# A change to a kernel

A Trainium2 kernel in raw Bass. Each change is traced through the code before it is run; then its result is given, and at the end why.

## The inputs

The reference program's inputs, by name, type and shape:

~~~text
x: float32 [3125, 256]
src: int32 [100000]
dst: int32 [100000]
edge_attr_64: float32 [100000, 64]
edge_type_16: int32 [100000]
edge_weight1: float32 [100000, 1]
L0_gnn_W1: float32 [320, 256]
L0_gnn_b1: float32 [256]
L0_gnn_W2: float32 [256, 256]
L0_gnn_b2: float32 [256]
L0_gnn_Wg: float32 [320, 256]
L0_gnn_bg: float32 [256]
L0_gnn_gamma: float32 [256]
L0_gnn_beta: float32 [256]
L0_mix_W_qk: float32 [2, 256, 256]
L0_mix_b_qk: float32 [2, 256]
L0_mix_W_v: float32 [256, 256]
L0_mix_b_v: float32 [256]
L0_mix_gamma: float32 [256]
L0_mix_beta: float32 [256]
L0_ffn_router_w: float32 [8, 256]
L0_ffn_w1: float32 [8, 256, 256]
L0_ffn_b1: float32 [8, 256]
L0_ffn_w2: float32 [8, 256, 256]
L0_ffn_b2: float32 [8, 256]
L1_gnn_weight: float32 [16, 256, 256]
L1_mix_Wq: float32 [256, 256]
L1_mix_Wkv: float32 [512, 256]
L1_mix_Wproj: float32 [256, 256]
L1_mix_bproj: float32 [256]
L1_ffn_W_gat: float32 [256, 16]
L1_ffn_att_src: float32 [4, 4]
L1_ffn_att_dst: float32 [4, 4]
L1_ffn_b_gat: float32 [16]
L1_ffn_ln_gamma: float32 [16]
L1_ffn_ln_beta: float32 [16]
L1_ffn_W1: float32 [4, 256, 512]
L1_ffn_b1: float32 [4, 512]
L1_ffn_W2: float32 [4, 512, 256]
L1_ffn_b2: float32 [4, 256]
L1_ffn_edge_index: int32 [2, 65536]
~~~

## The kernel

This version passes the check below. Parts that the changes do not touch are left out, as marked.

~~~python
import concourse.bass as bass
from concourse import mybir
from contextlib import ExitStack
F32, F32R, I32 = mybir.dt.float32, mybir.dt.float32r, mybir.dt.int32
ALU, ACT = mybir.AluOpType, mybir.ActivationFunctionType
AX = mybir.AxisListType
NODES, D, EDGES, DE = 3125, 256, 100000, 64
TP = 125
NT = NODES // TP
GROUP = 5
KB = D // 128
HALVES = ((0, 313), (313, 312))
GC = GROUP * TP
ET = 128
SUP = 4
ES = ET * SUP
NSUP = -(-EDGES // ES)
NET = NSUP * SUP
RELS, HEADS, HD = 16, 8, 32
WIN = 64
FAR_WIN = 512
# ... lines 22 to 24 left out
E0, E1 = 8, 4
F1 = 2 * D
GE, GSUP = 65536, 65536 // (128 * 4)
GH = 4
# ... lines 29 to 31 left out
class Chain:
    def __init__(self, eng, sem, base=0):
        self.eng, self.sem, self.base, self.n = eng, sem, base, 0
    def __call__(self, ins):
        self.n += 1
        ins.then_inc(self.sem, 1)
        self.eng.wait_ge(self.sem, self.base + self.n)
def bc(ap, dim, n):
    a = ap.unsqueeze(dim)
    shape = list(a.shape)
    shape[dim] = n
    return a.broadcast_to(shape)
# ... lines 44 to 46 left out
class Core:
    def __init__(self, nc, ctx, ins, out):
        self.nc, self.ctx, self.i, self.out = nc, ctx, ins, out
        self.live = []
        self.X = self.sb("X", [TP, NT, D])
        self.C = self.sb("C", [TP, NT, D])
        self.CT = self.sb("CT", [128, KB, NODES])
        self.big = self.sb("big", [128, 21504])
        self.ident = self.sb("ident", [128, 128])
        self.same_head = self.sb("same_head", [128, 128])
        self.mix = self.sb("mix", [128, KB, D])
# ... lines 58 to 63 stand in the diff
        self.kv = self.big[0:TP, 0:NT * 514].rearrange("p (t n) -> p t n", t=NT)
        self.sq = self.big[0:TP, 0:NT * D].rearrange("p (t n) -> p t n", t=NT)
        self.wt = self.big[:, 12864:12864 + 8192].rearrange("p (b n) -> p b n", b=KB)
        self.ready = nc.alloc_semaphore("constants_ready")
        self.psum = ctx.enter_context(nc.psum_tensor("psum", [128, 8, 512], F32))
        self.ps = [self.psum[:, i, :] for i in range(8)]
        self.table0 = nc.dram_tensor("table0", (NODES, 2 * D), F32, kind="Internal").ap()
        self.table1 = nc.dram_tensor("table1", (NODES * RELS, D), F32, kind="Internal").ap()
# ... lines 72 to 77 stand in the diff
        self.live.append(self.nc.alloc_semaphore(name))
        return self.live[-1]
# ... lines 80 to 83 left out
    def fence(self, eng):
        eng.wait_ge(self.ready, 1)
def stage_constants(c):
    nc = c.nc
    made, x_in = c.sem("const_steps"), c.sem("x_loaded")
    with nc.Block() as block:
# ... lines 90 to 95 left out
        def _(pool):
            step = Chain(pool, made)
            step(pool.memset(c.ident[:, :], 0.0))
            step(pool.affine_select(out=c.ident[:, :], in_=c.ident[:, :], compare_op=ALU.not_equal, fill=1.0,
                                    base=0, pattern=[[-1, 128]], channel_multiplier=1))
# ... lines 101 to 106 stand in the diff
                step(pool.memset(c.same_head[h * HD:(h + 1) * HD, h * HD:(h + 1) * HD], 1.0))
            pool.sem_inc(c.ready, 1)
# ... lines 109 to 120 left out
        do(do.eng.scalar_tensor_tensor(out=self.var, in0=self.gap, scalar=D / 4.0, in1=self.var, op0=ALU.mult, op1=ALU.add))
# ... lines 122 to 124 left out
        return do.eng.scalar_tensor_tensor(out=self.shift, in0=self.mean, scalar=-1.0, in1=self.rstd, op0=ALU.mult,
                                           op1=ALU.mult)
def stage_norm(c, tag, groups, keep):
    nc = c.nc
    ctx = ExitStack()
    with ctx:
# ... lines 131 to 137 left out
        rows = c.sb(tag + "rows", [TP, 2, max(width // 2, 1)], ctx=ctx)
        loads = [(g["w"], g["w_in"]) for g in groups] + [(g["bias"], g["bias_in"]) for g in groups if g["bias"] is not None]
# ... lines 140 to 146 left out
        w_in, dve_step = c.sem(tag + "w_in"), c.sem(tag + "dve_step")
        var_ready, std_ready, c_ready = c.sem(tag + "var"), c.sem(tag + "std"), c.sem(tag + "c_ready")
        staged, kept = c.sem(tag + "staged"), c.sem(tag + "kept")
        turned, unturned = c.sem(tag + "turned"), c.sem(tag + "unturned")
# ... lines 151 to 154 left out
        begun = c.sem(tag + "begun_storing")
# ... lines 156 to 169 left out
        def evac(eng, k, u, mine):
            t = k * GROUP + u
            col = 0
            for i, g in enumerate(groups):
                n = g["n"]
                if who[i][0] == mine:
# ... lines 176 to 190 left out
                    elif g["bias"] is not None:
                        ins = eng.tensor_tensor(dst, src, g["bias"], ALU.add)
# ... lines 193 to 296 left out
class Attention:
# ... lines 298 to 303 left out
        def sb(name, shape):
            return c.sb(tag + name, shape, ctx=ctx)
# ... lines 306 to 308 left out
        self.inv, self.at = sb("inv", [128, KB, N]), sb("at", [128, KB, N])
        self.loaded, self.q_in, self.low_ready, self.exp_ready, self.q_ready = (
            c.sem(tag + n) for n in ("loaded", "q_in", "low", "exp", "q_ready"))
        self.ctx_ready, self.at_ready, self.out_ready, self.halfway, self.added, self.part = (
            c.sem(tag + n) for n in ("ctx", "at", "out", "halfway", "added", "part"))
# ... lines 314 to 319 left out
        c, (h0, n), i = self.c, HALVES[h], g * 2 + h
# ... lines 321 to 347 left out
    def on_vector(self, dve, step, g, h, before):
        c, (h0, n), i = self.c, HALVES[h], g * 2 + h
        col = g * GC + h0
        low, q, inv, at = (a[:, :, 0:n] for a in (self.low, self.q, self.inv, self.at))
# ... lines 352 to 361 left out
        elif step in ("invert0", "invert1"):
# ... lines 363 to 368 left out
        else:
            dve.wait_ge(self.out_ready, i + 1)
            before()
            for b in range(KB):
                cols = c.agg[:, b, bass.ds(col, n)]
                c.fence(dve)
                ins = dve.scalar_tensor_tensor(out=cols, in0=c.ps[b][:, 0:n], scalar=self.bp[:, b:b + 1], in1=cols,
# ... lines 376 to 388 left out
        def sb(name, shape, dt=F32):
            return c.sb(tag + name, shape, dt, ctx=ctx)
        base_i, base_f = sb("base_i", [128, NSUP], I32), sb("base_f", [128, NSUP])
        src_i, rel = sb("src_i", [128, NET], I32), sb("rel", [128, NET])
        dst_i, neg = sb("dst_i", [128, NET], I32), sb("neg", [128, NET])
        far, far_i, most = sb("far", [1, 1]), sb("far_i", [1, 1], I32), sb("most", [128, 1])
        idx = sb("idx", [128, 2, SUP], I32)
        G = c.big[:, KB * AGGW:KB * AGGW + 2 * SUP * W].rearrange("p (j q w) -> p j q w", j=2, q=SUP)
        near_hot = sb("near_hot", [128, 2, WIN])
# ... lines 398 to 403 left out
        loads = [(base_i[:, :], c.i["dst_base"]), (src_i[:, :], c.i["src_t"]), (dst_i[:, :], c.i["dst_t"])]
# ... lines 405 to 415 left out
        loaded, prep, maxed, turned, flag, zeroed, first_done, cut = (
            c.sem(tag + n) for n in ("loaded", "prep", "maxed", "max_turned", "flag", "zeroed", "first_done", "cut"))
# ... lines 418 to 494 left out
            def step(k, u):
                for ahead, part in ((1, turn), (-2, total), (0, core), (3, edge_part)):
                    a = at(k, u + ahead)
                    if a:
                        part(a)
            loop(step)(pe)
        def act_pass(act, s, p):
            def step(k, u):
                a = at(k, u + 1)
                if not a:
                    return
                k, u, i, sp_, j, q = a
                act.wait_ge(s["z_turned"], p * NET + i + 3)
                act.wait_ge(s["core_ready"], p * NET + i + 1)
                act.activation(hT_hi[:, u % 2, :, :].rearrange("p b n -> p (b n)"),
                               c.ps[2 + u % 2][:, 0:KB * 128], ACT.Relu).then_inc(s["h_rounded"], 1)
                act.wait_ge(s["zs_ready"], p * NET + i + 2 * SUP + 1)
                act.wait_ge(s["msg_ready"], p * NET + i + 1)
                act.activation(gate[:, u % 2, :], Z[:, u % 2, D:2 * D], ACT.Sigmoid).then_inc(s["gate_ready"], 1)
                if q == SUP - 1 and not (isinstance(k, int) and sp_ + 2 >= NSUP):
                    rounded(sp_ + 2, j, k + 1)
# ... lines 516 to 523 left out
            def indices(sup, j):
                c.fence(dve)
                dve.tensor_copy(idx[:, j, :], src_i[:, bass.ds(sup * SUP, SUP)]).then_inc(s["idx_ready"], 1)
# ... lines 527 to 574 left out
            def step(k, u):
                for ahead, part in ((-1, message), (2, whole_row), (-1, hot), (1, hidden_lo)):
                    a = at(k, u + ahead)
                    if a:
                        part(a)
                a = at(k, u)
                if a and a[5] == SUP - 1 and not (isinstance(a[0], int) and a[3] + 2 >= NSUP):
                    attr_lo(a[3] + 2, a[4])
                a = at(k, u - 3)
                if a and a[5] == SUP - 1:
                    add_window(a)
# ... lines 586 to 613 left out
                    dve.sem_inc(s["h_ready"], 2)
# ... lines 615 to 669 left out
def stage_relations(c, tag):
    nc = c.nc
    ctx = ExitStack()
    RING = 4
    BODY = RING * SUP
    NB = NET // BODY
    HOTS = 2
    assert NB * BODY == NET and RING % 2 == 0
    with ctx:
        def sb(name, shape, dt=F32):
            return c.sb(tag + name, shape, dt, ctx=ctx)
        base_i, base_f = sb("base_i", [128, NSUP], I32), sb("base_f", [128, NSUP])
        src_i, rel = sb("src_i", [128, NET], I32), sb("rel", [128, NET])
        dst_i, neg = sb("dst_i", [128, NET], I32), sb("neg", [128, NET])
        type_i, norm = sb("type_i", [128, NET], I32), sb("norm", [128, NET])
        far, far_i, most = sb("far", [1, 1]), sb("far_i", [1, 1], I32), sb("most", [128, 1])
        idx = sb("idx", [128, RING, SUP], I32)
# ... lines 687 to 690 left out
        near_hot = sb("near_hot", [128, HOTS, SUP, WIN])
# ... lines 692 to 695 left out
        loads = [(base_i[:, :], c.i["dst_base"]), (src_i[:, :], c.i["src_t"]), (dst_i[:, :], c.i["dst_t"]),
                 (type_i[:, :], c.i["type_t"]), (norm[:, :], c.i["norm_t"])]
        attention = Attention(c, tag + "t_", ctx)
        loaded, prep, maxed, turned, flag, zeroed, first_done = (
            c.sem(tag + n) for n in ("loaded", "prep", "maxed", "max_turned", "flag", "zeroed", "first_done"))
# ... lines 701 to 762 left out
            def step(k, v, beside=None):
                a = at(k, v)
                if a:
                    total(a, beside)
# ... lines 767 to 771 left out
            def indices(sup, j):
                c.fence(dve)
                dve.tensor_copy(idx[:, j, :], src_i[:, bass.ds(sup * SUP, SUP)]).then_inc(s["idx_ready"], 1)
# ... lines 775 to 784 left out
                dve.tensor_tensor(made, made, bc(norm[:, at_sup], 2, width), ALU.mult).then_inc(s["hot_ready"], 1)
# ... lines 786 to 797 left out
            def step(k, v, beside=None):
                a = at(k, v + 1)
                if a:
                    hots(a)
                if beside:
                    for q in range(SUP // 2):
                        beside(q)
                a = at(k, v - 1)
                if a:
                    add_window(a)
                if beside:
                    for q in range(SUP // 2, SUP):
                        beside(q)
# ... lines 811 to 886 left out
        def sb(name, shape, dt=F32):
            return c.sb(tag + name, shape, dt, ctx=ctx)
# ... lines 889 to 897 left out
        top_ready, turned, diag_ready, spread = (c.sem(tag + n) for n in ("top", "turned", "diag", "spread"))
# ... lines 899 to 1022 left out
        folded, staged, turned, unturned, step_ready, var_ready, std_ready, loaded = (
            c.sem(tag + n) for n in ("folded", "staged", "turned", "unturned", "step", "var", "std", "loaded"))
# ... lines 1025 to 1103 left out
        self.hot = [c.sb(tag + f"hot{i}", [TP, NT, n], ctx=ctx) for i in range(2)]
# ... lines 1105 to 1148 left out
def stage_experts(c, tag, n_exp, F, out):
    nc = c.nc
    ctx = ExitStack()
    FB = F // 128
    NG = NT // GROUP
    UNITS = 2 * NG
    H = len(HALVES) * FB
    with ctx:
        def sb(name, shape, dt=F32):
            return c.sb(tag + name, shape, dt, ctx=ctx)
        w1, w2 = sb("w1", [128, 2, KB, F]), sb("w2", [128, 2, FB, D])
        b1, b2 = sb("b1", [128, 2, FB]), sb("b2", [TP, 2, D])
        tmp = sb("tmp", [TP, 2, D])
        hid = c.big[:, 0:2 * FB * GC].rearrange("p (j f n) -> p j f n", j=2, f=FB)
        w_in = [c.sem(tag + f"w_in{j}") for j in range(2)]
        h_psum, h_ready, y_psum, y_half, y_added = (c.sem(tag + n) for n in ("h_psum", "h_ready", "y_psum", "y_half", "y_added"))
        n_body = n_exp // 2
        with nc.Block() as block:
# ... lines 1167 to 1224 left out
            def _(act):
                act.sem_inc(h_ready, 4)
                with act.Fori(0, n_body) as b:
                    for v in range(UNITS):
# ... lines 1229 to 1231 left out
                        for h0, cols in HALVES:
                            for f in range(FB):
                                act.wait_ge(h_psum, (b * UNITS + v) * H + n + 1)
                                act.activation(hid[:, v % 2, f, h0:h0 + cols], c.ps[n % 4][:, 0:cols], ACT.Gelu,
                                               bias=b1[:, j, f:f + 1]).then_inc(h_ready, 1)
# ... lines 1237 to 1268 left out
def stage_router_and_experts(c, tag, F):
    nc = c.nc
    ctx = ExitStack()
    CH = GH + GH * E1
    BODY = 2 * SUP
    NB = GSUP // 2
    ROW_SLOTS = 4
# ... lines 1276 to 1278 left out
    with ctx:
        def sb(name, shape, dt=F32):
            return c.sb(tag + name, shape, dt, ctx=ctx)
        def heads(ap):
            return ap.rearrange("p t (h e) -> p t h e", h=GH)
        rows_s, rows_d = sb("rows_s", [TP, NT, CH]), sb("rows_d", [TP, NT, 2 * GH])
        att = sb("att", [TP, 5, GH * E1])
        t16, agg = sb("t16", [TP, NT, 16]), sb("agg", [TP, NT, 16])
        ends, ends_t, ends_d, ends_all = sb("ends", [TP, 2 * GH]), sb("ends_t", [2 * GH, 1]), sb("ends_d", [2 * GH, 2 * GH]), sb("ends_all", [TP, 2 * GH])
        low, high, mid = sb("low", [TP, NT, GH]), sb("high", [TP, NT, GH]), sb("mid", [TP, NT, GH])
# ... lines 1289 to 1299 stand in the diff
        H = len(HALVES) * FB
        SLOTS = (0, 1, 0, 1, 2)
        STEPS = 6
# ... lines 1303 to 1313 stand in the diff
        def leaky(do, dve, out, x):
            do(dve.scalar_tensor_tensor(out=out, in0=x, scalar=0.2, in1=x, op0=ALU.mult, op1=ALU.max))
        with nc.Block() as block:
            @block.sync
            def _(sp):
                for dst, src in loads:
                    sp.dma_start(dst, src).then_inc(loaded, 16)
                sp.wait_ge(tables, 1)
# ... lines 1322 to 1328 stand in the diff
                do = Chain(dve, steps)
                for n, out in ((0, a_src), (1, a_dst)):
# ... lines 1331 to 1347 left out
                do(dve.tensor_tensor(ends[:, 0:GH], ends_all[:, 0:GH], ends_all[:, GH:2 * GH], ALU.add))
                do(dve.tensor_reduce(far[:, 0:1], ends[0:1, 0:GH], AX.X, ALU.max))
# ... lines 1350 to 1362 stand in the diff
            def _(pe):
                pe.wait_ge(ends_ready, 1)
                pe.transpose(c.ps[0][0:2 * GH, 0:TP], ends[:, :], c.ident[0:TP, 0:TP]).then_inc(turned, 1)
# ... lines 1366 to 1372 stand in the diff
                        n = p * GSUP + k * ROW_SLOTS + j
                        pool.wait_ge(s["idx_ready"], n + 1)
                        pool.wait_ge(s["R_ready"], n + 1)
                        pool.sem_inc(s["begun"], 1)
                        for q in range(SUP):
                            pool.indirect_dma_start(S[:, j, q, :], None, c.gsrc,
                                                    bass.IndirectOffsetOnAxis(idx[:, j, 0, q:q + 1], 0)).then_inc(
# ... lines 1380 to 1383 left out
            def dve_pass(dve, p, turn, g):
                def indices(k, j):
                    c.fence(dve)
                    dve.tensor_copy(idx[:, j, 0, :], src_i[:, bass.ds((k * ROW_SLOTS + j) * SUP, SUP)]).then_inc(s["idx_half"], 1)
                    c.fence(dve)
                    dve.tensor_copy(idx[:, j, 1, :], dst_i[:, bass.ds((k * ROW_SLOTS + j) * SUP, SUP)]).then_inc(s["idx_ready"], 1)
# ... lines 1390 to 1408 stand in the diff
                    dve.wait_ge(s["spread_ready"], n * SUP + 1)
                    dve.tensor_copy(R[:, j % 2, :, 0:GH], w[:, j % 2, :, :]).then_inc(s["R_half"], 1)
                    dve.tensor_tensor(R[:, j % 2, :, GH:CH].rearrange("p q (h e) -> p q h e", h=GH),
                                      S[:, j, :, GH:CH].rearrange("p q (h e) -> p q h e", h=GH),
                                      bc(w[:, j % 2, :, :], 3, E1), ALU.mult).then_inc(s["R_ready"], 1)
                def hots(k, j):
                    for q in range(SUP):
                        i = p * GSUP * SUP + (k * ROW_SLOTS + j) * SUP + q
                        at = (k * ROW_SLOTS + j) * SUP + q
                        dve.wait_ge(s["tile_used"], i + 1)
                        if q == 0:
# ... lines 1420 to 1429 stand in the diff
                    weighted(k, j)
                    if not last:
                        indices(k + 1, j)
                    if not (last and j == ROW_SLOTS - 1):
                        logits(*((k, j + 1) if j + 1 < ROW_SLOTS else (k + 1, 0)))
                    hots(k, j)
# ... lines 1436 to 1443 left out
            def pe_pass(pe, p):
                def body(k, first, last):
                    for u in range(BODY):
# ... lines 1447 to 1465 stand in the diff
            with eng.If(more > 0):
                work(eng)
        with nc.Block() as block:
# ... lines 1469 to 1483 left out
                            pool.sem_inc(s["begun"], 1)
# ... lines 1485 to 1489 left out
                    pe.sem_inc(s["tile_used"], 2)
# ... lines 1491 to 1495 left out
            def _(dve):
                def work(dve):
# ... lines 1498 to 1505 left out
                    dve.sem_inc(s["R_ready"], ROW_SLOTS)
                    dve.sem_inc(s["spread_ready"], 1)
# ... lines 1508 to 1513 left out
                        dve.wait_ge(s["tile_used"], (p + 1) * GSUP * SUP + 2)
# ... lines 1515 to 1532 left out
                    do = Chain(dve, step, ROUNDS * PER + first.n)
# ... lines 1534 to 1542 stand in the diff
        w1_in, w2_in, zeroed, h_psum, h_ready, y_psum, y_kept, Y_in = (
            c.sem(tag + n) for n in ("w1_in", "w2_in", "zeroed", "h_psum", "h_ready", "y_psum", "y_kept", "Y_in"))
# ... lines 1545 to 1573 left out
        def sp_experts(sp):
            load_w1(sp, 0)
            load_w2(sp, 0)
            def expert(e, more):
                for g in range(NG):
# ... lines 1579 to 1586 left out
                    for a, b in ROWS:
                        c.fence(sp)
                        sp.dma_start(c.experts[bass.ds(e, 1), g * GC:(g + 1) * GC].rearrange("a (t p) d -> p (a t) d", p=TP)[a:b],
                                     y[a:b, SLOTS[g], :, :]).then_inc(y_stored[SLOTS[g]], 16)
            with sp.Fori(0, E1 - 1) as e:
                expert(e, True)
            expert(E1 - 1, False)
            for j in range(3):
                sp.wait_ge(y_stored[j], 32 * (E1 * USES[j] + 1))
            for e in range(E1):
                for a, b in ROWS:
                    sp.dma_start(Y[e][a:b, :, :], c.experts[e].rearrange("(t p) d -> p t d", p=TP)[a:b]).then_inc(Y_in, 16)
        def pe_experts(pe):
            def hidden(e, g, n):
                f, h = h_list[n]
                h0, cols = HALVES[h]
                if g == 0 and n == 0:
                    pe.wait_ge(w1_in, (e + 1) * 32)
                pe.wait_ge(h_ready, (e * NG + g) * H + n + 1)
                for kb in range(KB):
                    last = pe.matmul(c.ps[n % 4][:, 0:cols], w1[:, kb, f * 128:(f + 1) * 128],
                                     c.CT[:, kb, g * GC + h0:g * GC + h0 + cols], start=(kb == 0), stop=(kb == KB - 1))
                last.then_inc(h_psum, 1)
            def output(e, g, q):
                if q == 0:
# ... lines 1612 to 1619 stand in the diff
                                     stop=(f == FB - 1))
                last.then_inc(y_psum, 1)
            def do_step(n, e, g, step):
                work = []
                if e is not None:
                    ahead, q = pieces(step)
                    if after(e, g):
# ... lines 1627 to 1645 stand in the diff
                f, h = h_list[n]
                h0, cols = HALVES[h]
                if g == 0 and n == 0:
                    act.wait_ge(w1_in, (e + 1) * 32)
                if n == 0:
                    act.wait_ge(y_psum, (e * NG + g) * GROUP + 1)
                act.wait_ge(h_psum, (e * NG + g) * H + n + 1)
                act.activation(hid[:, SLOTS[g], f, h0:h0 + cols], c.ps[n % 4][:, 0:cols], ACT.Gelu,
                               bias=b1[:, f:f + 1]).then_inc(h_ready, 1)
            def keep(e, g, q):
                if q == 0:
# ... lines 1657 to 1668 stand in the diff
                        for m in made:
# ... lines 1670 to 1679 stand in the diff
            def _(sp):
                def work(sp):
                    sp.dma_start(gdst_v, rows_d[:, :, :]).then_inc(guarded, 16)
                    sp.wait_ge(guarded, 16)
                if_far(sp, work)
                sp.sem_inc(tables, 1)
                sp_experts(sp)
# ... lines 1687 to 1696 stand in the diff
            def _(act):
                act.sem_inc(h_ready, 4)
                act.sem_inc(y_kept, 2)
# ... lines 1700 to 1702 left out
                act.activation(own[:, :, :], own[:, :, :], ACT.Exp).then_inc(own_ready, 1)
# ... lines 1704 to 1707 left out
                act.activation(router.best[1][:, :], router.best[1][:, :], ACT.Exp).then_inc(e_ready, 1)
            @block.vector
# ... lines 1710 to 1723 stand in the diff
                do(dve.tensor_tensor(heads(t16[:, :, :]), heads(h), bc(own[:, :, :], 3, E1), ALU.mult))
                do(dve.tensor_tensor(t16[:, :, :], t16[:, :, :], acc[:, :, GH:CH], ALU.add))
# ... lines 1726 to 1822 left out
def prepare(i):
# ... lines 1824 to 1826 left out
    def cols(v):
# ... lines 1828 to 1833 left out
    dst = edges(i["dst"], -4000)
# ... lines 1835 to 1858 left out
    for tag, name, n in (("m0_", "L0_ffn_", E0), ("m1_", "L1_ffn_", E1)):
# ... lines 1860 to 1862 left out
        a[tag + "b2"] = np.ascontiguousarray(np.broadcast_to(i[name + "b2"][:, None, :], (n, TP, D)))
    a["gat_vectors"] = np.ascontiguousarray(np.broadcast_to(np.stack([i["L1_ffn_" + n].reshape(-1) for n in (
# ... lines 1865 to 1870 stand in the diff
    import concourse.bacc as bacc
    from concourse.bass_utils import run_bass_kernel_spmd as run
    nc = bacc.Bacc("TRN2", target_bir_lowering=False, num_devices=1)
    arrays = prepare({k: np.asarray(v) for k, v in inputs.items()})
    ins = {n: nc.dram_tensor(f"in_{n}", a.shape, mybir.dt.from_np(a.dtype), kind="ExternalInput").ap()
# ... lines 1876 to 1880 left out
~~~

## The check

Each version is built for the chip and then run in the instruction-level simulator with its race detector on. The run must end, and the outputs must be finite and agree with the reference within bounds. A version can fail by a data race, a semaphore race, a deadlock, NaN or inf, wrong values, a read of memory that it has not written, or a refusal by the build. The simulator fills memory that was never written with NaN and refuses most reads of bytes that still belong to an earlier tile.

## Change 1, to the kernel above

~~~diff
--- before.py
+++ after.py
@@ -58,6 +58,7 @@
         self.mix_c = self.sb("mix_c", [128, D])
         self.ones = self.sb("ones", [128, 128])
         self.iota = self.sb("iota", [128, 128])
+        self.row = self.sb("row", [128, 1])
         self.gate = self.sb("gate", [TP, NT, 16])
         self.eps = self.sb("eps", [128, 1])
         self.agg = self.big[:, 0:KB * AGGW].rearrange("p (b n) -> p b n", b=KB)
@@ -72,6 +73,7 @@
         self.gsrc = nc.dram_tensor("gsrc", (NODES, 20), F32, kind="Internal").ap()
         self.experts = nc.dram_tensor("experts", (E1, NODES, D), F32, kind="Internal").ap()
         self.gdst = nc.dram_tensor("gdst", (NODES, 8), F32, kind="Internal").ap()
+        self.gpart = nc.dram_tensor("gpart", (GSUP, SUP * 128), F32, kind="Internal").ap()
     def sb(self, name, shape, dt=F32, ctx=None):
         return (ctx or self.ctx).enter_context(self.nc.sbuf_tensor(name, shape, dt))
     def sem(self, name):
@@ -101,6 +103,8 @@
             step(pool.memset(c.ones[:, :], 1.0))
             step(pool.memset(c.eps[:, :], EPS))
             step(pool.iota(c.iota[:, :], pattern=[[1, 128]], base=0, channel_multiplier=0,
+                           allow_small_or_imprecise_dtypes=True))
+            step(pool.iota(c.row[:, :], pattern=[[0, 1]], base=0, channel_multiplier=1,
                            allow_small_or_imprecise_dtypes=True))
             step(pool.memset(c.same_head[:, :], 0.0))
             for h in range(128 // HD):
@@ -1289,11 +1293,12 @@
         x4, y4, own = sb("x4", [TP, NT, GH]), sb("y4", [TP, NT, GH]), sb("own", [TP, NT, GH])
         far, far_i = sb("far", [1, 2]), sb("far_i", [1, 1], I32)
         src_i, dst_i = sb("src_i", [128, GSUP * SUP], I32), sb("dst_i", [128, GSUP * SUP], I32)
-        lo, hi = sb("lo", [128, GSUP * SUP]), sb("hi", [128, GSUP * SUP])
         idx = sb("idx", [128, ROW_SLOTS, 2, SUP], I32)
         S, T = sb("S", [128, ROW_SLOTS, SUP, CH]), sb("T", [128, ROW_SLOTS, SUP, 2 * GH])
         w, R = sb("w", [128, 2, SUP, GH]), sb("R", [128, 2, SUP, CH])
-        row_hot, spread = sb("row_hot", [128, 2, TP]), sb("spread", [128, 2, NT, CH])
+        picked = sb("picked", [128, 2, SUP, 2 * GH])
+        turned_hot = sb("turned_hot", [128, 2, SUP * 128], F32R)
+        d_hi, d_lo = sb("d_hi", [TP, NT * 2 * GH], F32R), sb("d_lo", [TP, NT * 2 * GH], F32R)
         router = Router(c, tag, E1, ctx)
         st = sb("st", [TP, 4, NT])
         FB, NG = F // 128, NT // GROUP
@@ -1303,11 +1308,28 @@
         w1, w2, b1, b2 = sb("w1", [128, KB, F]), sb("w2", [128, FB, D]), sb("b1", [128, FB]), sb("b2", [1, D])
         hid = c.big[:, 0:3 * FB * GC].rearrange("p (j f n) -> p j f n", j=3, f=FB)
         y = c.big[0:TP, 3 * FB * GC:][:, 0:3 * GROUP * D].rearrange("p (j q d) -> p j q d", j=3, q=GROUP)
+        rest = c.big[:, 3 * FB * GC + 3 * GROUP * D:]
+        cuts = [0]
+        def part(n):
+            cuts.append(cuts[-1] + n)
+            return rest[:, cuts[-2]:cuts[-1]]
+        lo, hi = part(GSUP * SUP), part(GSUP * SUP)
+        both_lo, both_hi = (rest[:, n * GSUP * SUP:][:, 0:8 * GSUP * SUP].rearrange("p (b n) -> p b n", b=2)[:, :, 0:GSUP * SUP]
+                            for n in range(2))
+        dst_rows_i = rest[:, 6 * GSUP * SUP:][:, 0:GSUP * SUP].bitcast(I32)
+        spread = part(2 * SUP * NT * CH).rearrange("p (j q t c) -> p j q t c", j=2, q=SUP, t=NT)
+        row_hot = part(2 * SUP * TP).rearrange("p (j q n) -> p j q n", j=2, q=SUP)
+        off_row = part(2 * SUP * TP).rearrange("p (j q n) -> p j q n", j=2, q=SUP)
+        at_block = part(ROW_SLOTS * SUP * NT).rearrange("p (j q t) -> p j q t", j=ROW_SLOTS, q=SUP)
+        part_in = part(2 * SUP * 128).rearrange("p (j n) -> p j n", j=2)
+        chosen_rows = part(SUP * NT * 2 * GH).rearrange("p (q t c) -> p q t c", q=SUP, t=NT)
         Y = [c.big[0:TP, e * NT * D:(e + 1) * NT * D].rearrange("p (t d) -> p t d", t=NT) for e in range(E1 - 1)] + [c.C]
         zeros = sb("zeros", [1, NT * CH])
         h = c.gate[:, :, 0:16]
         a_src, a_dst, m_dst = rows_s[:, :, 0:GH], rows_d[:, :, 0:GH], rows_d[:, :, GH:2 * GH]
-        loads = [(att[:, :, :], c.i["gat_vectors"]), (src_i[:, :], c.i["gat_src"]), (dst_i[:, :], c.i["gat_dst"])]
+        loads = [(att[:, :, :], c.i["gat_vectors"]), (src_i[:, :], c.i["gat_src"]), (dst_i[:, :], c.i["gat_dst"]),
+                 (dst_rows_i, c.i["gat_dst_rows"])]
+        split_up, parts_in = c.sem(tag + "split_up"), c.sem(tag + "parts_in")
         loaded, steps, ends_ready, turned, diag_ready, all_ready, flag, tables, tables_in = (
             c.sem(tag + n) for n in ("loaded", "steps", "ends", "turned", "diag", "all", "flag", "tables", "tables_in"))
         gsrc_v, gdst_v = (a.rearrange("(t p) d -> p t d", p=TP) for a in (c.gsrc, c.gdst))
@@ -1322,7 +1344,10 @@
                 for a, b in ROWS:
                     sp.dma_start(gsrc_v[a:b], rows_s[a:b, :, :]).then_inc(tables_in, 16)
                     sp.dma_start(gdst_v[a:b], rows_d[a:b, :, :]).then_inc(tables_in, 16)
+                sp.wait_ge(split_up, 1)
+                sp.dma_start(c.gpart, both_hi[:, 1, :]).then_inc(parts_in, 16)
                 sp.wait_ge(tables_in, 64)
+                sp.wait_ge(parts_in, 16)
             @block.vector
             def _(dve):
                 dve.wait_ge(loaded, 16 * len(loads))
@@ -1350,13 +1375,15 @@
                 do(dve.tensor_scalar(far[:, 1:2], far[:, 0:1], SPAN, None, ALU.is_gt))
                 do(dve.tensor_copy(far_i[:, :], far[:, 1:2]))
                 dve.sem_inc(tables, 1)
-                do(dve.tensor_copy(hi[:, :], dst_i[:, :]))
-                do(dve.memset(lo[:, :], 0.0))
+                do(dve.tensor_copy(hi, dst_i[:, :]))
+                do(dve.tensor_copy(both_hi[:, 1, :], dst_rows_i))
+                do(dve.memset(both_lo, 0.0))
                 for k in range(1, NT + 1):
-                    do(dve.scalar_tensor_tensor(out=lo[:, :], in0=hi[:, :], scalar=float(k * TP), in1=lo[:, :],
+                    do(dve.scalar_tensor_tensor(out=both_lo, in0=both_hi, scalar=float(k * TP), in1=both_lo,
                                                 op0=ALU.is_ge, op1=ALU.add))
-                do(dve.scalar_tensor_tensor(out=hi[:, :], in0=lo[:, :], scalar=-float(TP), in1=hi[:, :], op0=ALU.mult,
+                do(dve.scalar_tensor_tensor(out=both_hi, in0=both_lo, scalar=-float(TP), in1=both_hi, op0=ALU.mult,
                                             op1=ALU.add))
+                dve.sem_inc(split_up, 1)
                 do(dve.tensor_scalar(src_i[:, :], src_i[:, :], float(NODES - 1), None, ALU.min))
                 do(dve.tensor_scalar(dst_i[:, :], dst_i[:, :], float(NODES - 1), None, ALU.min))
             @block.tensor
@@ -1366,7 +1393,8 @@
                 pe.wait_ge(diag_ready, 1)
                 pe.matmul(c.ps[1][0:TP, 0:2 * GH], c.ones[0:2 * GH, 0:TP], ends_d[:, :], start=True,
                           stop=True).then_inc(all_ready, 1)
-        def sums(mode, s):
+        near_hot, near_spread = row_hot[:, :, 0, :], spread[:, :, 0, :, :]
+        def counts(s):
             def pool_pass(pool, p, turn, g):
                 with pool.Fori(0, GSUP // ROW_SLOTS) as k:
                     for j in range(ROW_SLOTS):
@@ -1390,19 +1418,9 @@
                 def logits(k, j):
                     n = p * GSUP + k * ROW_SLOTS + j
                     dve.wait_ge(g[j], (turn * (GSUP // ROW_SLOTS) + k + 1) * 16 * 2 * SUP)
-                    src, dst, m = S[:, j, :, 0:GH], T[:, j, :, 0:GH], T[:, j, :, GH:2 * GH]
                     dve.wait_ge(s["R_ready"], n + ROW_SLOTS - 1)
-                    if mode == "above":
-                        dve.tensor_tensor(w[:, j % 2, :, :], src, m, ALU.is_gt).then_inc(s["w_ready"], 1)
-                        return
-                    dve.tensor_tensor(w[:, j % 2, :, :], src, dst, ALU.add).then_inc(s["e_steps"], 1)
-                    dve.wait_ge(s["e_steps"], n * 3 + 1)
-                    dve.scalar_tensor_tensor(out=w[:, j % 2, :, :], in0=w[:, j % 2, :, :], scalar=0.2, in1=w[:, j % 2, :, :],
-                                             op0=ALU.mult, op1=ALU.max).then_inc(s["e_steps"], 1)
-                    dve.wait_ge(s["e_steps"], n * 3 + 2)
-                    dve.tensor_tensor(w[:, j % 2, :, :], w[:, j % 2, :, :], m, ALU.subtract).then_inc(s["e_steps"], 1)
-                    dve.wait_ge(s["e_steps"], n * 3 + 3)
-                    dve.tensor_scalar(w[:, j % 2, :, :], w[:, j % 2, :, :], 0.0, None, ALU.min).then_inc(s["e_ready"], 1)
+                    dve.tensor_tensor(w[:, j % 2, :, :], S[:, j, :, 0:GH], T[:, j, :, GH:2 * GH],
+                                      ALU.is_gt).then_inc(s["w_ready"], 1)
                 def weighted(k, j):
                     n = p * GSUP + k * ROW_SLOTS + j
                     dve.wait_ge(s["w_ready"], n + 1)
@@ -1420,10 +1438,10 @@
                             dve.wait_ge(s["R_half"], p * GSUP + k * ROW_SLOTS + j + 1)
                             dve.wait_ge(s["R_ready"], p * GSUP + k * ROW_SLOTS + j + 1 + ROW_SLOTS)
                         c.fence(dve)
-                        dve.tensor_scalar(row_hot[:, q % 2, :], c.iota[:, 0:TP], hi[:, bass.ds(at, 1)], None,
+                        dve.tensor_scalar(near_hot[:, q % 2, :], c.iota[:, 0:TP], hi[:, bass.ds(at, 1)], None,
                                           ALU.is_equal).then_inc(s["hot_ready"], 1)
                         c.fence(dve)
-                        dve.scalar_tensor_tensor(out=spread[:, q % 2, :, :], in0=bc(c.iota[:, 0:NT], 2, CH),
+                        dve.scalar_tensor_tensor(out=near_spread[:, q % 2, :, :], in0=bc(c.iota[:, 0:NT], 2, CH),
                                                  scalar=lo[:, bass.ds(at, 1)], in1=bc(R[:, j % 2, q, :], 1, NT),
                                                  op0=ALU.is_equal, op1=ALU.mult).then_inc(s["spread_ready"], 1)
                 def supertile(k, j, last=False):
@@ -1447,19 +1465,19 @@
                         i = p * GSUP * SUP + k * BODY + u
                         pe.wait_ge(s["hot_ready"], i + 1)
                         pe.wait_ge(s["spread_ready"], i + 2)
-                        pe.matmul(c.ps[7][0:TP, 0:NT * CH], row_hot[:, u % 2, :],
-                                  spread[:, u % 2, :, :].rearrange("p t c -> p (t c)"),
+                        pe.matmul(c.ps[7][0:TP, 0:NT * CH], near_hot[:, u % 2, :],
+                                  near_spread[:, u % 2, :, :].rearrange("p t c -> p (t c)"),
                                   start=first and u == 0, stop=last and u == BODY - 1).then_inc(s["tile_used"], 1)
                 body(0, True, False)
                 with pe.Fori(1, NB - 1) as k:
                     body(k, False, False)
                 body(NB - 1, False, True)
             return pool_pass, dve_pass, pe_pass
-        names = ("idx_half", "idx_ready", "begun", "R_half", "R_ready", "e_steps", "e_ready", "w_ready",
+        names = ("idx_half", "idx_ready", "begun", "R_half", "R_ready", "w_ready",
                  "spread_ready", "hot_ready", "tile_used", "moved", "stored")
         acc = c.ps[7][0:TP, 0:NT * CH].rearrange("p (t c) -> p t c", t=NT)
         s = {n: c.sem(tag + "g_" + n) for n in names}
-        pool_pass, dve_pass, pe_pass = sums("above", s)
+        pool_pass, dve_pass, pe_pass = counts(s)
         gathered = [[c.sem(f"{tag}g_in{n}_{j}") for j in range(ROW_SLOTS)] for n in range(SETS)]
         def if_far(eng, work):
             more = eng.value_load(far_i[0:1, 0:1], min_val=0, max_val=1)
@@ -1534,9 +1552,92 @@
                     do(dve.tensor_copy(m_dst, own[:, :, :]))
                 half_steps = c.sem(tag + "g_half")
                 if_far(dve, work)
+        names = ("idx_ready", "begun", "cut", "part_in0", "part_in1", "turned_ready", "block_ready", "looked_up",
+                 "picked", "e_steps", "e_ready", "w_ready", "R_ready", "spread_ready", "off_ready", "hot_ready", "used")
         s = {n: c.sem(tag + "w_" + n) for n in names}
         w_in = [c.sem(f"{tag}w_in{j}") for j in range(ROW_SLOTS)]
-        wpool, wdve, _ = sums("weights", s)
+        found = c.psum[:, 4:6, :].rearrange("p b (h n) -> p (b h) n", h=2)
+        def gather_sources(pool):
+            with pool.Fori(0, GSUP // ROW_SLOTS) as k:
+                for j in range(ROW_SLOTS):
+                    pool.wait_ge(s["idx_ready"], k * ROW_SLOTS + j + 1)
+                    pool.sem_inc(s["begun"], 1)
+                    for q in range(SUP):
+                        pool.indirect_dma_start(S[:, j, q, :], None, c.gsrc,
+                                                bass.IndirectOffsetOnAxis(idx[:, j, 0, q:q + 1], 0)).then_inc(w_in[j], 16)
+        def weigh_edges(dve):
+            STEPS_E = 5
+            def indices(k, j):
+                c.fence(dve)
+                dve.tensor_copy(idx[:, j, 0, :], src_i[:, bass.ds((k * ROW_SLOTS + j) * SUP, SUP)]).then_inc(s["idx_ready"], 1)
+            def turned(k, j):
+                n = k * ROW_SLOTS + j
+                dve.wait_ge(s[f"part_in{j % 2}"], 16 * (k * (ROW_SLOTS // 2) + j // 2 + 1))
+                dve.wait_ge(s["looked_up"], n + 1)
+                dve.tensor_scalar(turned_hot[0:TP, j % 2, :], part_in[0:TP, j % 2, :], c.row[0:TP, :], None,
+                                  ALU.is_equal).then_inc(s["turned_ready"], 1)
+                c.fence(dve)
+                dve.tensor_tensor(at_block[:, j, :, :], bc(c.iota[:, 0:NT], 1, SUP),
+                                  bc(lo[:, bass.ds(n * SUP, SUP)], 2, NT), ALU.is_equal).then_inc(s["block_ready"], 1)
+            def pick(k, j):
+                n = k * ROW_SLOTS + j
+                dve.wait_ge(s["looked_up"], n + 1 + 2)
+                dve.wait_ge(s["block_ready"], n + 1)
+                dve.tensor_tensor(chosen_rows, found[:, :, 0:NT * 2 * GH].rearrange("p q (t c) -> p q t c", c=2 * GH),
+                                  bc(at_block[:, j, :, :], 3, 2 * GH), ALU.mult).then_inc(s["picked"], 1)
+                dve.wait_ge(s["picked"], n + 1)
+                dve.tensor_reduce(picked[:, j % 2, :, :], chosen_rows.rearrange("p q t c -> p q c t"), AX.X,
+                                  ALU.add).then_inc(s["e_steps"], 1)
+                x, d, m = w[:, j % 2, :, :], picked[:, j % 2, :, 0:GH], picked[:, j % 2, :, GH:2 * GH]
+                dve.wait_ge(s["e_steps"], n * STEPS_E + 1)
+                dve.wait_ge(w_in[j], (k + 1) * 16 * SUP)
+                dve.tensor_tensor(x, S[:, j, :, 0:GH], d, ALU.add).then_inc(s["e_steps"], 1)
+                dve.wait_ge(s["e_steps"], n * STEPS_E + 2)
+                dve.scalar_tensor_tensor(out=x, in0=x, scalar=0.2, in1=x, op0=ALU.mult, op1=ALU.max).then_inc(s["e_steps"], 1)
+                dve.wait_ge(s["e_steps"], n * STEPS_E + 3)
+                dve.tensor_tensor(x, x, m, ALU.subtract).then_inc(s["e_steps"], 1)
+                dve.wait_ge(s["e_steps"], n * STEPS_E + 4)
+                dve.tensor_scalar(x, x, 0.0, None, ALU.min).then_inc(s["e_steps"], 1)
+                dve.wait_ge(s["e_steps"], n * STEPS_E + 5)
+                dve.sem_inc(s["e_ready"], 1)
+            def weighted(k, j):
+                n = k * ROW_SLOTS + j
+                dve.wait_ge(s["w_ready"], n + 1)
+                dve.tensor_tensor(R[:, j % 2, :, GH:CH].rearrange("p q (h e) -> p q h e", h=GH),
+                                  S[:, j, :, GH:CH].rearrange("p q (h e) -> p q h e", h=GH),
+                                  bc(R[:, j % 2, :, 0:GH], 3, E1), ALU.mult).then_inc(s["R_ready"], 1)
+            def scattered(k, j):
+                n = k * ROW_SLOTS + j
+                dve.wait_ge(s["used"], n + 1)
+                dve.wait_ge(s["R_ready"], n + 1)
+                dve.tensor_tensor(spread[:, j % 2, :, :, :], bc(at_block[:, j, :, :], 3, CH), bc(R[:, j % 2, :, :], 2, NT),
+                                  ALU.mult).then_inc(s["spread_ready"], 1)
+            def supertile(k, j, last=False):
+                def ahead(n):
+                    return (k, j + n) if j + n < ROW_SLOTS else None if last else (k + 1, j + n - ROW_SLOTS)
+                weighted(k, j)
+                if not last:
+                    dve.wait_ge(s["R_ready"], k * ROW_SLOTS + j + 1)
+                    indices(k + 1, j)
+                if ahead(1):
+                    pick(*ahead(1))
+                if ahead(2):
+                    turned(*ahead(2))
+                scattered(k, j)
+            flat = rows_d[:, :, :].rearrange("p t c -> p (t c)")
+            cut = Chain(dve, s["cut"])
+            cut(dve.tensor_copy(d_hi[:, :], flat))
+            cut(dve.tensor_tensor(d_lo[:, :], flat, d_hi[:, :].bitcast(F32), ALU.subtract))
+            for j in range(ROW_SLOTS):
+                indices(0, j)
+            turned(0, 0)
+            turned(0, 1)
+            pick(0, 0)
+            with dve.Fori(0, GSUP // ROW_SLOTS - 1) as k:
+                for j in range(ROW_SLOTS):
+                    supertile(k, j)
+            for j in range(ROW_SLOTS):
+                supertile(GSUP // ROW_SLOTS - 1, j, last=True)
         own_in, own_ready, var_ready, std_ready, e_in, e_ready, chosen, guarded = (
             c.sem(tag + n) for n in ("own_in", "own_ready", "var", "std", "e_in", "e_out", "chosen", "guarded"))
         done2 = c.sem(tag + "steps2")
@@ -1612,8 +1713,9 @@
                     if g == 0:
                         pe.wait_ge(w2_in, (e + 1) * 32)
                     pe.wait_ge(h_ready, (e * NG + g + 1) * H + 4)
-                pe.wait_ge(y_kept, (e * NG + g) * GROUP + q + 1)
-                bank = c.ps[4 + q % 3][0:TP, 0:D]
+                pe.wait_ge(y_kept, (e * NG + g) * GROUP + q + (2 if g == 0 and q == 0 else 1))
+                half = (g * GROUP + q) % 2
+                bank = c.ps[6][0:TP, half * D:(half + 1) * D]
                 pe.matmul(bank, c.ones[0:1, 0:TP], b2[0:1, :], start=True, stop=False)
                 for f in range(FB):
                     last = pe.matmul(bank, hid[:, SLOTS[g], f, q * TP:(q + 1) * TP], w2[:, f, :], start=False,
@@ -1627,19 +1729,35 @@
                         work += [(hidden, *after(e, g), m) for m in ahead]
                     if q is not None:
                         work += [(output, e, g, q)]
+                if not (isinstance(n, int) and n + 2 >= GSUP):
+                    look_up(n + 2, (n if step is None else step) % 2)
+                j = (n if step is None else step) % 2
+                pe.wait_ge(s["hot_ready"], n + 1)
+                pe.wait_ge(s["spread_ready"], n + 1)
                 for u in range(SUP):
-                    i = n * SUP + u
-                    pe.wait_ge(s["hot_ready"], i + 1)
-                    pe.wait_ge(s["spread_ready"], i + 2)
-                    pe.matmul(c.ps[7][0:TP, 0:NT * CH], row_hot[:, u % 2, :],
-                              spread[:, u % 2, :, :].rearrange("p t c -> p (t c)"), start=False,
-                              stop=isinstance(n, int) and i == GSUP * SUP - 1).then_inc(s["tile_used"], 1)
+                    last = pe.matmul(c.ps[7][0:TP, 0:NT * CH], row_hot[:, j, u, :],
+                                     spread[:, j, u, :, :].rearrange("p t c -> p (t c)"), start=False,
+                                     stop=isinstance(n, int) and n == GSUP - 1 and u == SUP - 1)
+                    if u == SUP - 1:
+                        last.then_inc(s["used"], 1)
                     if u < len(work):
                         work[u][0](*work[u][1:])
+            def look_up(n, j):
+                pe.wait_ge(s["turned_ready"], n + 1)
+                if not (isinstance(n, int) and n == 0):
+                    pe.wait_ge(s["picked"], n)
+                for q in range(SUP):
+                    out = found[:, q, 0:NT * 2 * GH]
+                    hot = turned_hot[0:TP, j, q * 128:(q + 1) * 128]
+                    pe.matmul(out, hot, d_hi[:, :], start=True, stop=False)
+                    last = pe.matmul(out, hot, d_lo[:, :], start=False, stop=True)
+                last.then_inc(s["looked_up"], 1)
             pe.wait_ge(zeroed, 1)
             pe.matmul(c.ps[7][0:TP, 0:NT * CH], c.ones[0:1, 0:TP], zeros[0:1, :], start=True, stop=False)
+            look_up(0, 0)
             for n in range(H):
                 hidden(0, 0, n)
+            look_up(1, 1)
             program(pe, do_step)
         def act_experts(act):
             def gelu(e, g, n):
@@ -1657,12 +1775,34 @@
                     j = SLOTS[g]
                     act.wait_ge(y_stored[j], 32 * (e * USES[j] + SLOTS[:g].count(j) + 1))
                 act.wait_ge(y_psum, (e * NG + g) * GROUP + q + 1 + 2 * GROUP)
-                act.activation(y[:, SLOTS[g], q, :], c.ps[4 + q % 3][0:TP, 0:D], ACT.Copy).then_inc(y_kept, 1)
+                half = (g * GROUP + q) % 2
+                act.activation(y[:, SLOTS[g], q, :], c.ps[6][0:TP, half * D:(half + 1) * D], ACT.Copy).then_inc(y_kept, 1)
+            def weights(n, j):
+                act.wait_ge(s["e_ready"], n + 1)
+                act.wait_ge(s["spread_ready"], n - 1) if not (isinstance(n, int) and n < 2) else None
+                act.activation(R[:, j, :, 0:GH], w[:, j, :, :], ACT.Exp).then_inc(s["w_ready"], 1)
+            def rows(n, j):
+                act.wait_ge(s["used"], n + 1)
+                for q in range(SUP):
+                    c.fence(act)
+                    act.activation(off_row[:, j, q, :], c.iota[:, 0:TP], ACT.Square, scale=-1.0,
+                                   bias=hi[:, bass.ds(n * SUP + q, 1)]).then_inc(s["off_ready"], 1)
+                act.wait_ge(s["off_ready"], n * SUP + SUP)
+                act.activation(row_hot[:, j, :, :], off_row[:, j, :, :], ACT.Relu, scale=-1.0,
+                               bias=c.ones[:, 0:1]).then_inc(s["hot_ready"], 1)
+            def load_part(n, j):
+                if not (isinstance(n, int) and n < 2):
+                    act.wait_ge(s["turned_ready"], n - 1)
+                c.fence(act)
+                act.dma_start(part_in[:, j, :], c.gpart[bass.ds(n, 1), :].broadcast_to([128, SUP * 128])).then_inc(
+                    s[f"part_in{j}"], 16)
             def do_step(n, e, g, step):
+                j = (n if step is None else step) % 2
                 if not (isinstance(n, int) and n == GSUP - 1):
-                    j = 1 - (n if step is None else step) % 2
-                    act.wait_ge(s["e_ready"], n + 2)
-                    act.activation(w[:, j, :, :], w[:, j, :, :], ACT.Exp).then_inc(s["w_ready"], 1)
+                    weights(n + 1, 1 - j)
+                    rows(n + 1, 1 - j)
+                if not (isinstance(n, int) and n + 4 >= GSUP):
+                    load_part(n + 4, j)
                 if e is not None and step > 0:
                     made, q = pieces(step - 1)
                     if after(e, g):
@@ -1670,10 +1810,14 @@
                             gelu(*after(e, g), m)
                     if q is not None:
                         keep(e, g, q)
+            load_part(0, 0)
+            load_part(1, 1)
+            rows(0, 0)
+            load_part(2, 0)
+            load_part(3, 1)
             for n in range(H):
                 gelu(0, 0, n)
-            act.wait_ge(s["e_ready"], 1)
-            act.activation(w[:, 0, :, :], w[:, 0, :, :], ACT.Exp).then_inc(s["w_ready"], 1)
+            weights(0, 0)
             program(act, do_step)
         with nc.Block() as block:
             @block.sync
@@ -1687,10 +1831,11 @@
             @block.gpsimd
             def _(pool):
                 pool.wait_ge(tables, 2)
-                wpool(pool, 0, 0, w_in)
+                gather_sources(pool)
             @block.tensor
             def _(pe):
-                pe.sem_inc(s["tile_used"], 2)
+                pe.sem_inc(s["used"], 2)
+                pe.sem_inc(s["looked_up"], 2)
                 pe.sem_inc(y_psum, 2 * GROUP)
                 pe_experts(pe)
             @block.scalar
@@ -1710,14 +1855,12 @@
             def _(dve):
                 do = Chain(dve, done2)
                 dve.memset(zeros[:, :], 0.0).then_inc(zeroed, 1)
-                dve.sem_inc(s["R_ready"], ROW_SLOTS)
-                dve.sem_inc(s["spread_ready"], 1)
                 do(dve.tensor_tensor(x4[:, :, :], a_src, a_dst, ALU.add))
                 leaky(do, dve, y4[:, :, :], x4[:, :, :])
                 dve.tensor_tensor(own[:, :, :], y4[:, :, :], m_dst, ALU.subtract).then_inc(own_in, 1)
-                wdve(dve, 0, 0, w_in)
+                weigh_edges(dve)
                 dve.wait_ge(own_ready, 1)
-                dve.wait_ge(s["tile_used"], GSUP * SUP + 2)
+                dve.wait_ge(s["used"], GSUP + 2)
                 do(dve.tensor_tensor(x4[:, :, :], acc[:, :, 0:GH], own[:, :, :], ALU.add))
                 do(dve.tensor_scalar(x4[:, :, :], x4[:, :, :], 1e-16, None, ALU.add))
                 do(dve.reciprocal(y4[:, :, :], x4[:, :, :]))
@@ -1865,6 +2008,7 @@
         "att_src", "att_dst", "b_gat", "ln_gamma", "ln_beta")]), (TP, 5, 16)))
     for n, row in (("gat_src", 0), ("gat_dst", 1)):
         a[n] = np.ascontiguousarray(i["L1_ffn_edge_index"][row].reshape(-1, ET).T)
+    a["gat_dst_rows"] = np.ascontiguousarray(i["L1_ffn_edge_index"][1].reshape(GSUP, -1))
     return a
 def kernel(**inputs):
     import numpy as np
~~~

### Trace

1. Hunks in order.
 - `row`, a [128, 1] constant from a pool iota.
 - `gpart`, DRAM (GSUP, 512).
 - In the router stage, `lo`, `hi`, `row_hot` and `spread` stop being `sb` buffers. They become slices of `rest`, the tail of `c.big`, together with `off_row`, `at_block`, `part_in`, `chosen_rows` and the staging views `both_lo`, `both_hi`, `dst_rows_i`.
 - `picked`, `turned_hot`, `d_hi`, `d_lo` are new `sb` buffers, the last three F32R.
 - sync stores `gpart`; vector computes both splits.
 - `sums` shrinks to `counts`.
 - `weigh_edges`, `look_up`, `weights`, `rows`, `load_part` replace the weights pass. PSUM `found` sits in banks 4 and 5.
 - The expert output moves from banks 4 to 6 to the two halves of bank 6, with a changed `y_kept` wait.
 - `used` replaces `tile_used`; `prepare` adds `gat_dst_rows`.

2. Layout of `rest`. GSUP = 128, SUP = 4, so GSUP*SUP = 512. With F = F1 = 512 (the stage's argument is not printed), FB = 4 and GC = 625, so `hid` is 3*4*625 = 7500 columns and `y` is 3*5*256 = 3840. `rest` begins at column 11340 and holds 10164. CH = 20. The parts are:
 - lo 0..512, hi 512..1024
 - spread 1024..5024, row_hot 5024..6024, off_row 6024..7024
 - at_block 7024..7424, part_in 7424..8448, chosen_rows 8448..9248

 9248 fits in 10164.

3. Do the staging views collide with live data? `both_lo` covers 0..512 and 2048..2560, `both_hi` 512..1024 and 2560..3072, `dst_rows_i` 3072..3584. The ranges 2048..2560, 2560..3072 and 3072..3584 lie under `spread`. The sync engine stores `both_hi[:, 1, :]` after `split_up`, then runs `sp.wait_ge(parts_in, 16)` before its block ends. All writers of `spread` sit in later blocks. `lo` and `hi` equal the b = 0 halves. No clobber here.

4. Are the split values right? Row n of `gat_dst_rows` holds edges 512n..512n+511, and `gat_dst` column t, partition p holds edge 128t+p, so `turned_hot[:, j, q*128:]` has the same order as column 4n+q. `both_hi[:, 1, :]` is [128, 512], the shape of `gpart`. `c.row` is written in `stage_constants` before `ready`. Values agree.

5. Start-up of the new pipeline. `looked_up` and `used` begin at 2.
 - DVE `turned(0,0)` needs `looked_up` >= 1, and `turned(0,1)` >= 2; both are met by the base.
 - ACT `load_part(2, 0)` needs `turned_ready` >= 1, which `turned(0,0)` gives.
 - `rows(0,0)` needs `used` >= 1.
 - `pick(0,0)` needs 3, given by `look_up(0, 0)`.
 - PE `look_up(1, 1)` needs `picked` >= 1.

 Nothing circles.

6. A middle trip, n = 50.
 - DVE: weighted 50 (`w_ready` 51), pick 51 (`looked_up` 54, so look_up 51 is done, at PE step 49), turned 52 (`looked_up` 53, look_up 50), then scattered 50 (`used` 51, so tile 48 is done).
 - PE: look_up 52 needs `turned_ready` 53 and `picked` 52, both earlier in that DVE trip.
 - ACT: weights 51 needs `e_ready` 52; rows 51 needs `used` 52, so tile 49 is done.

 At the end, n + 2 >= GSUP and n + 4 >= GSUP cut off the work ahead. No deadlock shows.

7. `found` in banks 4 and 5: four columns of 200 floats at stride 256, two per bank. Each `start=True` clears the bank's bits, but the neighbour's pair of matmuls has ended by then, so its data stand. DVE reads after `looked_up`, and PE rewrites after `picked`. One PSUM input in `tensor_tensor` is legal.

8. Bank 6. `bank = c.ps[6][0:TP, half * D:(half + 1) * D]`; ACT reads the same bank in `keep`. `y_kept` has a base of 2. Output number 3 of expert 0 (g = 0, q = 3) waits for 0 + 3 + 1 = 4, so two real keeps: outputs 0 and 1. Output 2, in half 0, need not be kept. PE may then write half 1 while ACT still reads half 0: same bank, same quadrants. The Trainium skill's PSUM page says TensorE and ScalarE on one bank and quadrant at once raise a collision, disjoint columns included. Before, successive outputs went to `c.ps[4 + q % 3]`, different banks within a group. Only `g == 0 and q == 0` got the stricter wait. Does something else order the pair? ACT's `keep` for q runs in its step q + 1, while PE issues the next output in its own step q + 1. PE's step waits `hot_ready` >= n + 1, where ACT's `rows` for tile n was issued in ACT step n - 1, ahead of that step's `keep`. Thus the wait does not cover the keep of the previous output. `spread_ready` comes from DVE, whose only dependence on ACT is through the weights and rows side. The overlap stays possible.

9. Who else writes `rest`? `Y = [c.big[0:TP, e * NT * D:(e + 1) * NT * D] ...` for e = 0..2 covers columns 0..19200. In terms of `rest` that is 0..7860: `lo`, `hi`, all of `spread`, `row_hot`, `off_row`, `at_block` and part of `part_in`. Previously those edge buffers were outside `big`, so Y met only `hid` and `y`.

10. What gates the Y loads? In `sp_experts`: `sp.wait_ge(y_stored[j], 32 * (E1 * USES[j] + 1))` for three j, then at once `sp.dma_start(Y[e][a:b, :, :], ...)`. There is no wait on `used`, `spread_ready` or `hot_ready`, and the three statements stand together with nothing left out between them. So the loads follow the last `keep`, not the last edge tile.

11. Can the last edge tile be later than the last keep? STEPS = 6, and ACT keeps `pieces(step - 1)` for step > 0, so the five outputs q leave PE in steps 0..4 and the last keep is in ACT step 5, waiting only for `y_psum` of PE step 4. PE step 5 of that group still has four matmuls reading `row_hot` and `spread`. ACT's `rows` in that trip asks only that the preceding tile be used. Experts take 4*5*6 = 120 steps of 128 tiles. The body of `program` is left out, but wherever the other 8 fall, at least PE's step 5 tile is unordered with the chain keep, store, `y_stored`, Y load. If the 8 come last, DVE's `scattered` and ACT's `rows` also write under the DMA.

12. Which bytes? The last tile, 127, uses j = 1: `spread` at rest 3024..5024 is big 14364..16364, inside Y[2] (12800..19200). `row_hot[:, 1]` at rest 5524..6024 is big 16864..17364, inside Y[2] too. The Y DMA writes partitions 0..124 there; PE reads all 128. No semaphore the sync engine waits on follows those reads.

13. Remaining places. `R[:, j, :, 0:GH]` is rewritten by `weights(n)` after `spread_ready` n - 1, so scattered n - 2 is done. `w` is rewritten by pick n + 1 after weighted n waited `w_ready`. `S` is refilled after `R_ready`. `load_part(n)` waits for the reader turned n - 2. These close.

14. Forecast. The unordered pair of steps 10 to 12 holds for any shape of `program`: Y DMA writes against PE reads of `spread` and `row_hot`. The bank 6 overlap of step 8 is met earlier in the run and is of the same kind. No refusal by the build or deadlock came out ahead of them. The expected outcome is a data race.

Verdict before the run: it fails with a data race (chance of passing: 8 in 100).

### Result

The version failed with a data race.

~~~text
PsumBankConflict: PSUM bank conflict (core 0): Activation READ(psum) and the earlier PE WRITE(psum) both use PSUM bank 6, partitions 0-31, and nothing orders them: the earlier instruction is PE instruction #13788 and engine Activation is only synchronized with PE instructions through #13768.
Prior Instruction I-16991 :  PE Matmult out=[dt.float32@psum_set+3328:[[4096, 125], [1, 256]]] in=[dt.float32@g1_w2_set+768:[[1024, 128], [1, 256]], dt.float32@big_set+2000:[[21504, 128], [1, 125]]] start_tensor_calc=False stop_tensor_calc=True tile_size=(128, 128) tile_position=(0, 0)  update:S[g1_y_psum]++1
Current Instruction I-18962 : ACT Activation wait:S[g1_y_psum]>=R[Activation_tmp_18959] out=[dt.float32@big_set+7500:[[21504, 125], [1, 256]]] in=[dt.float32@psum_set+3072:[[4096, 125], [1, 256]], 0, 1, 0] func=ActivationFunctionType.Copy  update:S[g1_y_kept]++1
~~~

## Trying a fix

Step 8 found it. PE #13788 writes bank 6 from +3328, output 1's half, while `keep` reads output 0 at +3072; both `y_kept` waits equal base 2. Every output needs the previous keep. Steps 10 to 12's unguarded Y loads need `used` on sync, so both are mended.

~~~diff
--- before.py
+++ after.py
@@ -1695,4 +1695,5 @@
             for j in range(3):
                 sp.wait_ge(y_stored[j], 32 * (E1 * USES[j] + 1))
+            sp.wait_ge(s["used"], GSUP + 2)
             for e in range(E1):
                 for a, b in ROWS:
@@ -1714,5 +1715,5 @@
                         pe.wait_ge(w2_in, (e + 1) * 32)
                     pe.wait_ge(h_ready, (e * NG + g + 1) * H + 4)
-                pe.wait_ge(y_kept, (e * NG + g) * GROUP + q + (2 if g == 0 and q == 0 else 1))
+                pe.wait_ge(y_kept, (e * NG + g) * GROUP + q + 2)
                 half = (g * GROUP + q) % 2
                 bank = c.ps[6][0:TP, half * D:(half + 1) * D]
~~~

With base 2, output m now waits for m real keeps, so bank 6 is never read and written together. The keep it needs depends on PE's preceding step only, so no cycle appears. The last `used` count follows every access to the edge buffers under Y, and PE never waits for Y. Left-out users of `c.big`, or bounds on values, could still hide a second fault, but a pass is likelier. Chance of passing: 77 in 100.

The patched version passed the check.

The run confirms both waits together; the `used` wait was not tested alone, and nothing ran on a chip. The patch cures the fault. It gives up overlap of an output with the preceding `keep`, and it also puts the loads of `Y[0]` and `Y[3]` behind the last tile, although both lie outside the edge buffers. "Both `y_kept` waits equal base 2" holds only for expert 0, g = 0; "PE's preceding step only" omits DVE's `e_ready` and `turned_ready` and sync's `y_stored`.

## Why change 1 failed

The conflict goes by bank and partitions, as the message says; the Trainium skill's PSUM page agrees, disjoint columns included. The earlier kernel had the same lag in `y_kept`, but `c.ps[4 + q % 3]` kept adjacent outputs in different banks. Where the two accesses coincide on a chip, the PSUM page predicts a collision error and mostly wrong reads; this was not run.

The trace in hindsight. The forecast was right, and step 8 decided it. One clause of step 8 is too narrow: DVE also waits on `part_in`, which ACT's `load_part` raises. That load is issued two ACT steps before the keep in question and does not order it, so the conclusion of step 8 stands.

Step 2 took F = 512 from an unprinted argument; the message's 7500 and the `w2` stride of 1024 confirm it. Steps 8 and 11 took the order of outputs from `pieces`, which is left out, and step 11 said that the body of `program` is left out.

The second fault, in steps 9 to 12, was not shown by any run, because the failing run stopped earlier. The patched version orders it by `sp.wait_ge(s["used"], GSUP + 2)` before the Y loads.

To carry over. When a change packs results that had separate PSUM banks into column halves of one bank, subtract the semaphore's starting value from the producer's wait. Then check that this count, or another wait, puts every earlier read of that bank by another engine in the same 32-partition quadrants, not just of the same half, before the write.
